# A change to a kernel

A Trainium2 kernel in raw Bass. Each change is traced through the code before it is run; then its result is given, and at the end why.

## The inputs

From the reference program:

~~~python
kernel_name = 'mk_decoder_preln_d1_seqx_r4_97a3f2'
~~~

The reference program's inputs, by name, type and shape:

~~~text
x: float32 [32, 112, 256]
ctx_1024: float32 [32, 375, 256]
L0_attn_wq: float32 [256, 8, 128]
L0_attn_wk: float32 [256, 8, 128]
L0_attn_wv: float32 [256, 8, 128]
L0_attn_wo: float32 [8, 128, 256]
L0_ffn_w1: float32 [1024, 256]
L0_ffn_b1: float32 [1024]
L0_ffn_w2: float32 [256, 1024]
L0_ffn_b2: float32 [256]
~~~

## The kernel

This version passes the check below.

~~~python
from contextlib import ExitStack
from typing import Any, NamedTuple
import numpy as np
import concourse.bass as bass
from concourse import mybir
F32 = mybir.dt.float32
F16 = mybir.dt.float16
F32R = mybir.dt.float32r
BF16 = mybir.dt.bfloat16
I16 = mybir.dt.int16
ACT = mybir.ActivationFunctionType
ALU = mybir.AluOpType
AX_X = mybir.AxisListType.X
P = 128
BANK = 512
SLOTS = 4
UNROLL = 4
LN_EPS, RMS_EPS = 1e-5, 1e-6
QK_SCALE = 1.0 / 128.0
QK_LIFT = 32.0
GELU_C0 = float(np.sqrt(2.0 / np.pi))
GELU_C1 = GELU_C0 * 0.044715
ACT_FRAC, W_FRAC = 16.0, 64.0
Q_MIN, Q_MAX = -128.0, 127.0
ROTARY_BASE = 2500
class Batch(NamedTuple):
    base: Any
    off: int
    def plus(self, d):
        return Batch(self.base, self.off + d)
    def inside(self, total):
        return not isinstance(self.base, int) or 0 <= self.base + self.off < total
    def has(self, d):
        return not isinstance(self.base, int) or self.base + self.off - d >= 0
FIRST, SECOND, THIRD = Batch(0, -1), Batch(0, 0), Batch(0, 1)
def done(j):
    return j.base + j.off + 1
def half(j, n):
    return (j.base + j.off) * 2 + n + 1
def landed(j):
    return j.base * (16 // SLOTS) + 16 * (j.off // SLOTS) + 16
def decoder_layer(nc, x, ctx_rows, wq, wk, wv, wo, w1, b1, w2, b2, tables, out):
    B, T, M = x.shape
    S = ctx_rows.shape[1]
    _, H, D = wq.shape
    HD = H * D
    F = w1.shape[0]
    MC = M // P
    FC = F // P
    SC = 3
    SP = S // SC
    HH = H // 2
    HALF = D // 2
    VW = D + 1
    OH = BANK // VW
    assert S == SC * SP and D == P and HH * T <= BANK and SP <= P and B % UNROLL == 0 and UNROLL % SLOTS == 0
    with ExitStack() as stack:
        def sb(name, shape, dt=F32):
            return stack.enter_context(nc.sbuf_tensor(name, shape, dt))
        def sem(name):
            return stack.enter_context(nc.semaphore(name))
        ident = sb("ident", [P, P])
        ident_b = sb("ident_b", [P, P], BF16)
        cos_t = sb("cos_t", [T, D])
        sin_t = sb("sin_t", [T, D])
        nhalf = sb("nhalf", [T, H])
        ln_eps = sb("ln_eps", [T, 1])
        rms_eps = sb("rms_eps", [T, H])
        w_raw = sb("w_raw", [P, MC, 3, HD])
        wqkv_hi = sb("wqkv_hi", [P, MC, 3, HD], F32R)
        wqkv_lo = sb("wqkv_lo", [P, MC, 3, HD], F32R)
        place = w_raw[:, :, :, :].rearrange("p c w n -> p (c w n)")
        wo_raw = place[:, 0:H * M].rearrange("p (h m) -> p h m", h=H)
        w1_raw = place[:, 2 * HD:4 * HD].rearrange("p (c m) -> p c m", c=FC)
        w2_raw = place[:, 4 * HD:6 * HD].rearrange("p (c f) -> p c f", c=MC)
        w1_q = place[:, 2 * HD:3 * HD].bitcast(BF16).rearrange("p (c m) -> p c m", c=FC)
        w2_q = place[:, 4 * HD:5 * HD].bitcast(BF16).rearrange("p (c f) -> p c f", c=MC)
        p_sb = place[0:T, 3 * HD:3 * HD + H * T]
        on = place[0:T, 5 * HD:6 * HD]
        wo_hi = sb("wo_hi", [P, H, M], F32R)
        wo_lo = sb("wo_lo", [P, H, M], F32R)
        w1T = sb("w1T", [P, MC, FC, P], BF16)
        w2T = sb("w2T", [P, FC, M], BF16)
        b1_raw = sb("b1_raw", [P, FC])
        b1_int = sb("b1_int", [P, FC], I16)
        b1_clip = sb("b1_clip", [P, FC])
        b1_col = sb("b1_col", [P, FC])
        b2_raw = sb("b2_raw", [T, M])
        b2_int = sb("b2_int", [T, M], I16)
        b2_clip = sb("b2_clip", [T, M])
        b2_rows = sb("b2_rows", [T, M])
        x_in = sb("x_in", [T, SLOTS, M])
        ctx_in = sb("ctx_in", [SP, 2, SC, M])
        ctx_hi = sb("ctx_hi", [SP, SC, M], F32R)
        ctx_lo = sb("ctx_lo", [SP, SC, M], F32R)
        stat = [sb(f"stat{n}", [T, 6]) for n in range(3)]
        mv = [sb(f"mv{n}", [T, 2]) for n in range(3)]
        ve = [sb(f"ve{n}", [T, 1]) for n in range(3)]
        rstd = [sb(f"rstd{n}", [T, 1]) for n in range(3)]
        wait_cell = sb("wait_cell", [1, 3])
        pool_cell = sb("pool_cell", [1, 1])
        xn1 = sb("xn1", [T, M])
        xnT_hi = sb("xnT_hi", [P, MC, T], F32R)
        xnT_lo = sb("xnT_lo", [P, MC, T], F32R)
        sq = sb("sq", [T, 2, HD])
        turn_c = sb("turn_c", [T, 2, HD])
        turn_s = sb("turn_s", [T, 2, HD])
        ss = sb("ss", [T, 2, H])
        ms = sb("ms", [T, 2, H])
        rms = sb("rms", [T, 2, H])
        qkn = sb("qkn", [T, 2, HD])
        qkT_hi = sb("qkT_hi", [P, 2, H * T], F16)
        qkT_lo = sb("qkT_lo", [P, 2, H * T], F16)
        v_sb = sb("v_sb", [T, H, VW])
        rden = sb("rden", [T, H])
        oT_hi = sb("oT_hi", [P, H, T], F32R)
        oT_lo = sb("oT_lo", [P, H, T], F32R)
        x2 = sb("x2", [T, 2, M])
        xn2 = sb("xn2", [T, M])
        xn2T = sb("xn2T", [P, MC, T])
        ctxT = sb("ctxT", [P, MC, S])
        h_sq = sb("h_sq", [SP, SC * T])
        h_t = sb("h_t", [SP, SC * T])
        g = sb("g", [SP, SC * T])
        g_hi = sb("g_hi", [SP, SC, T], F32R)
        g_lo = sb("g_lo", [SP, SC, T], F32R)
        x3 = sb("x3", [T, M])
        x3b = sb("x3b", [T, M])
        xq_int = sb("xq_int", [T, M], I16)
        xq = sb("xq", [T, M], BF16)
        xqT = sb("xqT", [P, MC, T], BF16)
        f_int = sb("f_int", [P, FC * T], I16)
        f_q = sb("f_q", [P, FC, T], BF16)
        y_all = sb("y_out", [P, SLOTS, M])
        y_out = y_all[0:T]
        w1_int = sb("w1_int", [P, FC, M], I16)
        w2_int = y_all[:, :, :].rearrange("p a m -> p (a m)").bitcast(I16).rearrange("p (c f) -> p c f", c=MC)
        psum = stack.enter_context(nc.psum_tensor("psum", [P, 8, BANK], F32))
        def bank(n, width, dt=F32):
            return psum[:, n, 0:width] if dt == F32 else psum[:, n, :].bitcast(dt)[:, 0:width]
        qT_ps, kT_ps = psum[:, 0:2, 0:HH * T], psum[:, 2:4, 0:HH * T]
        q_ps, k_ps, v_ps = psum[0:T, 4:6, :], psum[0:T, 2:4, :], psum[0:T, 0:2, :]
        s_ps = psum[0:T, 0:2, 0:HH * T]
        o_ps = psum[0:T, 4:7, 0:OH * VW]
        oT_ps = psum[:, 2:4, 0:HH * T]
        y_ps = bank(6, M)[0:T]
        xn2T_ps = bank(6, MC * T)
        h_ps = bank(7, SC * T)[0:SP]
        ctx_ps = bank(7, M)[0:T]
        xqT_ps = bank(7, MC * T, BF16)
        f_ps = psum[:, 4:6, 0:FC // 2 * T]
        f2_ps = bank(7, M)[0:T]
        ctxT_ps = psum[:, 0:2, 0:S]
        xnT_ps = bank(0, MC * T)
        table_in, wo_in, w1_in, w2_in, b_in = map(sem, ("table_in", "wo_in", "w1_in", "w2_in", "b_in"))
        qkv_in = [sem(f"w{n}{c}_in") for n in "qkv" for c in range(MC)]
        x_landed = [sem(f"x_landed{s}") for s in range(SLOTS)]
        ctx_landed = [sem(f"ctx_landed{s}") for s in range(SLOTS)]
        out_stored = [sem(f"out_stored{s}") for s in range(SLOTS)]
        ident_b_done, const_done, w_hi_done, w_lo_done, wo_done = map(sem, (
            "ident_b_done", "const_done", "w_hi_done", "w_lo_done", "wo_done"))
        w_int_done, w_q_done, wT_ready, wT_copied, b_int_done, b_clip_done, b_done = map(sem, (
            "w_int_done", "w_q_done", "wT_ready", "wT_copied", "b_int_done", "b_clip_done", "b_done"))
        xnT_ready, q_ready, k_ready, v_ready, qT_ready, kT_ready, s_ready, o_ready = map(sem, (
            "xnT_ready", "q_ready", "k_ready", "v_ready", "qT_ready", "kT_ready", "s_ready", "o_ready"))
        oT_ready, y_ready, xn2T_ready, ctxT_ready, h_ready, ctxout_ready, xqT_ready, f_ready, f2_ready = map(sem, (
            "oT_ready", "y_ready", "xn2T_ready", "ctxT_ready", "h_ready", "ctxout_ready", "xqT_ready", "f_ready", "f2_ready"))
        xnT_hi_done, q_copied, q_squared, k_copied, k_squared, v_copied, qT_hi_done, kT_hi_done = map(sem, (
            "xnT_hi_done", "q_copied", "q_squared", "k_copied", "k_squared", "v_copied", "qT_hi_done", "kT_hi_done"))
        qT_lo_done, kT_lo_done = sem("qT_lo_done"), sem("kT_lo_done")
        exp_done, p_done, oT_hi_done, xn2T_copied, ctxT_copied, h_squared, tanh_done, xqT_copied, f_int_done = map(sem, (
            "exp_done", "p_done", "oT_hi_done", "xn2T_copied", "ctxT_copied", "h_squared", "tanh_done", "xqT_copied", "f_int_done"))
        stat_done = [sem(f"stat_done{n}") for n in range(3)]
        mv_done = [sem(f"mv_done{n}") for n in range(3)]
        ve_done = [sem(f"ve_done{n}") for n in range(3)]
        rstd_done = [sem(f"rstd_done{n}") for n in range(3)]
        xn1_done, xnT_lo_done, q_summed, k_summed, q_cos_done, k_cos_done, q_sin_done, k_sin_done, q_turned, k_turned = map(sem, (
            "xn1_done", "xnT_lo_done", "q_summed", "k_summed", "q_cos_done", "k_cos_done", "q_sin_done", "k_sin_done", "q_turned", "k_turned"))
        q_ms_done, k_ms_done, q_rms_done, k_rms_done, q_normed, k_normed, rden_done, on_done = map(sem, (
            "q_ms_done", "k_ms_done", "q_rms_done", "k_rms_done", "q_normed", "k_normed", "rden_done", "on_done"))
        oT_lo_done, x2_done, xn2_done, h_u_done, g_done, x3_done = map(sem, (
            "oT_lo_done", "x2_done", "xn2_done", "h_u_done", "g_done", "x3_done"))
        g_hi_done, g_lo_done, ctx_hi_done, ctx_lo_done = map(sem, (
            "g_hi_done", "g_lo_done", "ctx_hi_done", "ctx_lo_done"))
        x3b_done, xq_int_done, xq_done, f_q_done, out_done = map(sem, (
            "x3b_done", "xq_int_done", "xq_done", "f_q_done", "out_done"))
        N_TABLES = 3
        qk_summed, qk_turned = (q_summed, k_summed), (q_turned, k_turned)
        cos_done, sin_done = (q_cos_done, k_cos_done), (q_sin_done, k_sin_done)
        qk_ms_done, qk_rms_done, qk_normed = (q_ms_done, k_ms_done), (q_rms_done, k_rms_done), (q_normed, k_normed)
        qk_copied, qk_squared = (q_copied, k_copied), (q_squared, k_squared)
        def iterations(eng, body):
            end = B - UNROLL
            for i in (FIRST, SECOND, THIRD):
                body(i)
            for n in range(2, UNROLL):
                body(Batch(0, n))
            with eng.Fori(1, end // UNROLL) as turn:
                base = eng.snap(turn * UNROLL)
                for u in range(UNROLL):
                    body(Batch(base, u))
            for n in range(end, B + 3):
                body(Batch(0, n))
        block = stack.enter_context(nc.Block())
        @block.sync
        def _(sp):
            def load_x(j):
                sp.dma_start(x_in[:, j.off % SLOTS, :], x_at(j)).then_inc(x_landed[j.off % SLOTS], 16)
            def load_ctx(j):
                sp.dma_start(ctx_in[:, j.off % 2], ctx_at(j)).then_inc(ctx_landed[j.off % SLOTS], 16)
            def x_at(j):
                return x[bass.ds(j.base + j.off, 1)].rearrange("o t m -> (o t) m")
            def ctx_at(j):
                return ctx_rows[bass.ds(j.base + j.off, 1)].rearrange("o (p c) m -> (o p) c m", c=SC)
            load_x(Batch(0, 0))
            for src, dst in ((tables[0:P, 0:P], ident[:, :]), (tables[P:P + T, 0:D], cos_t[:, :]),
                             (tables[P + T:P + 2 * T, 0:D], sin_t[:, :])):
                sp.dma_start(dst, src).then_inc(table_in, 16)
            for n, w in enumerate((wq, wk, wv)):
                for c in range(MC):
                    sp.dma_start(w_raw[:, c, n, :],
                                 w[c * P:(c + 1) * P].rearrange("p h d -> p (h d)")).then_inc(qkv_in[n * MC + c], 16)
            load_x(Batch(0, 1))
            sp.dma_start(b1_raw[:, :], b1.rearrange("(p c) -> p c", c=FC)).then_inc(b_in, 16)
            sp.dma_start(b2_raw[:, :], b2.rearrange("(o f) -> o f", o=1).broadcast_to([T, M])).then_inc(b_in, 16)
            load_ctx(Batch(0, 0))
            sp.wait_ge(w_lo_done, 3 * MC)
            sp.dma_start(w1_raw, w1.rearrange("(p c) m -> p c m", c=FC)).then_inc(w1_in, 16)
            sp.dma_start(w2_raw, w2.rearrange("(c p) f -> p c f", p=P)).then_inc(w2_in, 16)
            sp.dma_start(wo_raw, wo.rearrange("h d m -> d h m")).then_inc(wo_in, 16)
            for n in range(1, SLOTS):
                if n > 1:
                    load_x(Batch(0, n))
                else:
                    load_ctx(Batch(0, n))
            def body(i):
                b, d = i.plus(-1), i.plus(-3)
                if d.inside(B):
                    sp.wait_ge(out_done, done(d))
                    sp.dma_start(out[bass.ds(d.base + d.off, 1)].rearrange("o t m -> (o t) m"),
                                 y_out[:, d.off % SLOTS, :]).then_inc(out_stored[d.off % SLOTS], 16)
                nxt = b.plus(2)
                if b.inside(B) and nxt.inside(B):
                    sp.wait_ge(ctxT_ready, done(b))
                    sp.wait_ge(ctx_lo_done, done(b))
                    load_ctx(nxt)
                nxt = b.plus(SLOTS)
                if b.inside(B) and nxt.inside(B):
                    sp.wait_ge(x2_done, done(b))
                    load_x(nxt)
            iterations(sp, body)
            for s in range(SLOTS):
                sp.wait_ge(out_stored[s], 16 * (B // SLOTS))
        @block.gpsimd
        def _(pool):
            pool.memset(nhalf[:, :], -0.5).then_inc(const_done, 1)
            pool.memset(ln_eps[:, :], LN_EPS).then_inc(const_done, 1)
            pool.memset(rms_eps[:, :], RMS_EPS / QK_LIFT ** 2).then_inc(const_done, 1)
            pool.memset(v_sb[:, :, D:VW], 1.0).then_inc(const_done, 1)
            pool.memset(pool_cell[:, :], 0.0).then_inc(const_done, 1)
            pool.wait_ge(const_done, 5)
            pool.wait_ge(table_in, 16 * N_TABLES)
            def carry_wait():
                pool.tensor_tensor(pool_cell[:, :], pool_cell[:, :], pool_cell[:, :], ALU.mult)
            def root(n, j):
                if n < 2:
                    pool.wait_ge(mv_done[n], done(j))
                    pool.tensor_tensor(ve[n][:, :], mv[n][:, 1:2], ln_eps[:, :], ALU.add).then_inc(ve_done[n], 1)
                pool.wait_ge(ve_done[n], done(j))
                pool.tensor_tensor(rstd[n][:, :], ve[n][:, :], nhalf[:, 0:1], ALU.pow).then_inc(rstd_done[n], 1)
            def rms_root(w, j):
                pool.wait_ge(qk_summed[w], done(j))
                pool.tensor_tensor(ms[:, w, :], ss[:, w, :], rms_eps[:, :], ALU.add).then_inc(qk_ms_done[w], 1)
                pool.wait_ge(qk_ms_done[w], done(j))
                pool.tensor_tensor(rms[:, w, :], ms[:, w, :], nhalf[:, 0:H], ALU.pow).then_inc(qk_rms_done[w], 1)
            def split_g(j):
                pool.wait_ge(g_hi_done, done(j))
                pool.tensor_tensor(g_lo[:, :, :].rearrange("s c t -> s (c t)"), g[:, :],
                                   g_hi[:, :, :].rearrange("s c t -> s (c t)").bitcast(F32),
                                   ALU.subtract).then_inc(g_lo_done, 1)
            def split_ctx(j):
                pool.wait_ge(ctx_hi_done, done(j))
                pool.tensor_tensor(ctx_lo[:, :, :], ctx_in[:, j.off % 2], ctx_hi[:, :, :].bitcast(F32),
                                   ALU.subtract).then_inc(ctx_lo_done, 1)
            def add_b2(j):
                pool.wait_ge(x3_done, done(j))
                pool.tensor_tensor(x3b[:, :], x3[:, :], b2_rows[:, :], ALU.add).then_inc(x3b_done, 1)
            def mask_later_keys(j):
                pool.wait_ge(exp_done, done(j))
                carry_wait()
                p = p_sb.rearrange("k (h t) -> k h t", h=H)
                pool.affine_select(out=p, in_=p, compare_op=ALU.is_ge, fill=0.0, base=0,
                                   pattern=[[0, H], [1, T]], channel_multiplier=-1).then_inc(p_done, 1)
            def body(i):
                a, b, c, d, n, m = i, i.plus(-1), i.plus(-2), i.plus(-3), i.plus(1), i.plus(2)
                A, B_, C, D_, N, M_ = (j.inside(B) for j in (a, b, c, d, n, m))
                if i is FIRST:
                    root(0, n)
                if B_:
                    mask_later_keys(b)
                if A:
                    rms_root(0, a)
                if C:
                    split_g(c)
                if C:
                    root(2, c)
                if A:
                    rms_root(1, a)
                if B_:
                    split_ctx(b)
                if C:
                    add_b2(c)
                if B_:
                    root(1, b)
                if M_:
                    root(0, m)
            iterations(pool, body)
        @block.vector
        def _(dve):
            def fixed(out_, in_):
                return dve.tensor_scalar(out_, in_, Q_MAX, Q_MIN, ALU.min, ALU.max)
            dve.wait_ge(table_in, 16 * N_TABLES)
            dve.tensor_copy(ident_b[:, :], ident[:, :]).then_inc(ident_b_done, 1)
            def layer_stats(*norms):
                for n, rows, j in norms:
                    dve.bn_stats(stat[n][:, :], rows).then_inc(stat_done[n], 1)
                for n, rows, j in norms:
                    dve.wait_ge(stat_done[n], done(j))
                    dve.memset(wait_cell[:, n:n + 1], 0.0)
                    dve.bn_aggr(mv[n][:, :], stat[n][:, :]).then_inc(mv_done[n], 1)
                    if n == 2:
                        dve.wait_ge(mv_done[n], done(j))
                        dve.tensor_scalar(ve[n][:, :], mv[n][:, 1:2], LN_EPS, 1.0 / ACT_FRAC ** 2,
                                          ALU.add, ALU.mult).then_inc(ve_done[n], 1)
            def x_rows(j):
                return 0, x_in[:, j.off % SLOTS, :], j
            def x2_rows(j):
                return 1, x2[:, j.off % 2, :], j
            def wait_x(j):
                dve.wait_ge(x_landed[j.off % SLOTS], landed(j))
            def normalise_x(j):
                dve.wait_ge(rstd_done[0], done(j))
                dve.tensor_scalar(xn1[:, :], x_in[:, j.off % SLOTS, :], mv[0][:, 0:1], rstd[0][:, 0:1],
                                  ALU.subtract, ALU.mult).then_inc(xn1_done, 1)
            def split_xnT(j):
                dve.wait_ge(xnT_hi_done, done(j))
                dve.tensor_tensor(xnT_lo[:, :, :].rearrange("p c t -> p (c t)"), xnT_ps,
                                  xnT_hi[:, :, :].rearrange("p c t -> p (c t)").bitcast(F32),
                                  ALU.subtract).then_inc(xnT_lo_done, 1)
            def split_projection(n):
                for c in range(MC):
                    dve.wait_ge(w_hi_done, n * MC + c + 1)
                    dve.tensor_tensor(wqkv_lo[:, c, n, :], w_raw[:, c, n, :], wqkv_hi[:, c, n, :].bitcast(F32),
                                      ALU.subtract).then_inc(w_lo_done, 1)
            def clip_weights(n):
                dve.wait_ge(w_int_done, n + 1)
                fixed((w1_q, w2_q)[n], (w1_int[:, :, :], w2_int)[n]).then_inc(w_q_done, 1)
            def fixed_biases():
                dve.wait_ge(b_in, 32)
                dve.tensor_scalar(b1_int[:, :], b1_raw[:, :], W_FRAC, None, ALU.mult).then_inc(b_int_done, 1)
                dve.tensor_scalar(b2_int[:, :], b2_raw[:, :], W_FRAC, None, ALU.mult).then_inc(b_int_done, 1)
                dve.wait_ge(b_int_done, 2)
                fixed(b1_clip[:, :], b1_int[:, :]).then_inc(b_clip_done, 1)
                fixed(b2_clip[:, :], b2_int[:, :]).then_inc(b_clip_done, 1)
                dve.wait_ge(b_clip_done, 2)
                dve.tensor_scalar(b1_col[:, :], b1_clip[:, :], ACT_FRAC / W_FRAC, None, ALU.mult).then_inc(b_done, 1)
                dve.tensor_scalar(b2_rows[:, :], b2_clip[:, :], 1.0 / W_FRAC, None, ALU.mult).then_inc(b_done, 1)
            def split_wo():
                dve.wait_ge(wo_done, 1)
                dve.tensor_tensor(wo_lo[:, :, :], wo_raw, wo_hi[:, :, :].bitcast(F32), ALU.subtract).then_inc(wo_done, 1)
            def normalise_x2(j):
                dve.wait_ge(rstd_done[1], done(j))
                dve.tensor_scalar(xn2[:, :], x2[:, j.off % 2, :], mv[1][:, 0:1], rstd[1][:, 0:1],
                                  ALU.subtract, ALU.mult).then_inc(xn2_done, 1)
            def sum_squares(w, j, hs=slice(0, H)):
                dve.wait_ge(qk_squared[w], done(j))
                return dve.tensor_reduce(ss[:, w, hs], heads(sq[:, w, :])[:, hs, :], AX_X, ALU.add)
            def heads(ap):
                return ap.rearrange("t (h d) -> t h d", h=H)
            def turn_cos(w, j):
                dve.wait_ge(qk_squared[w], done(j))
                dve.tensor_tensor(turn_c[:, w, :].rearrange("t (b h d) -> t b h d", b=2, d=D),
                                  (q_ps, k_ps)[w].rearrange("t b (h d) -> t b h d", d=D),
                                  cos_t[:, :].unsqueeze(1).unsqueeze(1).broadcast_to([T, 2, HH, D]),
                                  ALU.mult).then_inc(cos_done[w], 1)
            def turn_sin(w, j):
                halves = (q_ps, k_ps)[w].rearrange("t b (h two f) -> t (b h) two f", two=2, f=HALF)[:, :, ::-1, :]
                table = sin_t[:, :].rearrange("t (two f) -> t two f", two=2).unsqueeze(1).broadcast_to([T, H, 2, HALF])
                dve.tensor_tensor(turn_s[:, w, :].rearrange("t (h two f) -> t h two f", two=2, f=HALF),
                                  halves, table, ALU.mult).then_inc(sin_done[w], 1)
            def turn(w, j):
                dve.wait_ge(cos_done[w], done(j))
                dve.wait_ge(sin_done[w], done(j))
                dve.tensor_tensor(turn_c[:, w, :], turn_c[:, w, :], turn_s[:, w, :], ALU.add).then_inc(qk_turned[w], 1)
            def normalise_k(j):
                dve.wait_ge(k_turned, done(j))
                dve.wait_ge(k_rms_done, done(j))
                dve.tensor_tensor(heads(qkn[:, 1, :]), heads(turn_c[:, 1, :]),
                                  rms[:, 1, :].unsqueeze(2).broadcast_to([T, H, D]), ALU.mult).then_inc(k_normed, 1)
            def gelu_inner(j):
                dve.wait_ge(h_squared, done(j))
                dve.scalar_tensor_tensor(out=h_t[:, :], in0=h_sq[:, :], scalar=GELU_C0, in1=h_ps,
                                         op0=ALU.add, op1=ALU.mult).then_inc(h_u_done, 1)
            def gelu_outer(j):
                dve.wait_ge(tanh_done, done(j))
                dve.scalar_tensor_tensor(out=g[:, :], in0=h_t[:, :], scalar=1.0,
                                         in1=h_ps, op0=ALU.add, op1=ALU.mult).then_inc(g_done, 1)
            def invert_sums(j):
                dve.wait_ge(o_ready, done(j))
                full = H // OH
                rest = H - full * OH
                for ps, hs, nb in ((o_ps[:, 0:full, :], slice(0, full * OH), full),
                                   (o_ps[:, full:full + 1, 0:rest * VW], slice(full * OH, H), 1)):
                    dve.reciprocal(rden[:, hs].rearrange("t (b h) -> t b h", b=nb).unsqueeze(3),
                                   ps.rearrange("t b (h e) -> t b h e", e=VW)[:, :, :, D:VW]).then_inc(rden_done, 1)
            def residual_ctx(j):
                dve.wait_ge(ctxout_ready, done(j))
                dve.scalar_tensor_tensor(out=x3[:, :], in0=ctx_ps, scalar=0.5, in1=x2[:, j.off % 2, :],
                                         op0=ALU.mult, op1=ALU.add).then_inc(x3_done, 1)
                dve.wait_ge(x3_done, done(j))
                layer_stats((2, x3[:, :], j))
            def quantise_x3(j):
                dve.wait_ge(rstd_done[2], done(j))
                dve.tensor_scalar(xq_int[:, :], x3[:, :], mv[2][:, 0:1], rstd[2][:, 0:1],
                                  ALU.subtract, ALU.mult).then_inc(xq_int_done, 1)
                dve.wait_ge(xq_int_done, done(j))
                fixed(xq[:, :], xq_int[:, :]).then_inc(xq_done, 1)
            def split_qkT(w, j):
                dve.wait_ge((qT_hi_done, kT_hi_done)[w], done(j))
                dve.tensor_tensor(qkT_lo[:, w, :].rearrange("p (b n) -> p b n", b=2), (qT_ps, kT_ps)[w],
                                  qkT_hi[:, w, :].rearrange("p (b n) -> p b n", b=2),
                                  ALU.subtract).then_inc((qT_lo_done, kT_lo_done)[w], 1)
            def split_oT(n, j):
                dve.wait_ge(oT_hi_done, half(j, n))
                hs = slice(n * HH, (n + 1) * HH)
                dve.tensor_tensor(oT_lo[:, hs, :].rearrange("p h t -> p (h t)"), oT_ps[:, n, :],
                                  oT_hi[:, hs, :].rearrange("p h t -> p (h t)").bitcast(F32),
                                  ALU.subtract).then_inc(oT_lo_done, 1)
            def clip_hidden(j):
                for n in range(2):
                    dve.wait_ge(f_int_done, half(j, n))
                    dve.tensor_scalar(f_q[:, n * FC // 2:(n + 1) * FC // 2, :].rearrange("p c t -> p (c t)"),
                                      f_int[:, n * FC // 2 * T:(n + 1) * FC // 2 * T], Q_MAX, None,
                                      ALU.min).then_inc(f_q_done, 1)
            def residual_attention(j):
                dve.wait_ge(y_ready, done(j))
                dve.tensor_tensor(x2[:, j.off % 2, :], y_ps, x_in[:, j.off % SLOTS, :], ALU.add).then_inc(x2_done, 1)
            def residual_out(j):
                dve.wait_ge(f2_ready, done(j))
                dve.wait_ge(x3b_done, done(j))
                if j.has(SLOTS):
                    dve.wait_ge(out_stored[j.off % SLOTS], landed(j.plus(-SLOTS)))
                dve.scalar_tensor_tensor(out=y_out[:, j.off % SLOTS, :], in0=f2_ps, scalar=1.0 / (ACT_FRAC * W_FRAC),
                                         in1=x3b[:, :], op0=ALU.mult, op1=ALU.add).then_inc(out_done, 1)
            def body(i):
                a, b, c, d, n, m = i, i.plus(-1), i.plus(-2), i.plus(-3), i.plus(1), i.plus(2)
                A, B_, C, D_, N, M_ = (j.inside(B) for j in (a, b, c, d, n, m))
                if B_:
                    split_qkT(0, b)
                if C:
                    normalise_x2(c)
                if B_:
                    split_qkT(1, b)
                if D_:
                    residual_out(d)
                if i is FIRST:
                    wait_x(n)
                    layer_stats(x_rows(n))
                if i is THIRD:
                    fixed_biases()
                if i is FIRST:
                    normalise_x(n)
                    split_xnT(n)
                    split_projection(0)
                    split_projection(1)
                    split_projection(2)
                if A:
                    turn_cos(0, a)
                    turn_sin(0, a)
                if N and i is not FIRST:
                    normalise_x(n)
                if C:
                    gelu_inner(c)
                if A:
                    sum_squares(0, a).then_inc(q_summed, 1)
                if i is THIRD:
                    split_wo()
                if C:
                    gelu_outer(c)
                if A:
                    turn(0, a)
                    turn_cos(1, a)
                if B_:
                    invert_sums(b)
                if A:
                    turn_sin(1, a)
                if C:
                    residual_ctx(c)
                if A:
                    sum_squares(1, a, slice(0, HH))
                if B_:
                    split_oT(0, b)
                if C:
                    quantise_x3(c)
                if A:
                    sum_squares(1, a, slice(HH, H)).then_inc(k_summed, 1)
                if i is SECOND:
                    split_xnT(n)
                    clip_weights(0)
                if B_:
                    split_oT(1, b)
                if A:
                    turn(1, a)
                if N and i is not FIRST and i is not SECOND:
                    split_xnT(n)
                if A:
                    normalise_k(a)
                if C:
                    clip_hidden(c)
                if i is SECOND:
                    clip_weights(1)
                if B_:
                    residual_attention(b)
                if M_:
                    wait_x(m)
                if B_:
                    dve.wait_ge(x2_done, done(b))
                if B_ or M_:
                    layer_stats(*([x2_rows(b)] if B_ else []), *([x_rows(m)] if M_ else []))
            iterations(dve, body)
        @block.scalar
        def _(act):
            def copy(dst, src):
                return act.activation(dst, src, ACT.Copy)
            def split_projections():
                split_xnT(Batch(0, 0))
                for n in range(3):
                    for c in range(MC):
                        act.wait_ge(qkv_in[n * MC + c], 16)
                        copy(wqkv_hi[:, c, n, :], w_raw[:, c, n, :]).then_inc(w_hi_done, 1)
            def round_weights():
                for landed_, rounded, raw in ((w1_in, w1_int[:, :, :], w1_raw), (w2_in, w2_int, w2_raw)):
                    act.wait_ge(landed_, 16)
                    act.activation(rounded, raw, ACT.Copy, scale=W_FRAC).then_inc(w_int_done, 1)
            def split_wo():
                act.wait_ge(wo_in, 16)
                copy(wo_hi[:, :, :], wo_raw).then_inc(wo_done, 1)
            def copy_wT(n):
                act.wait_ge(wT_ready, n + 1)
                dst = (w1T[:, :, :, :].rearrange("p m c f -> p m (c f)"),
                       w2T[:, :, :].rearrange("p (b c) m -> p b (c m)", b=2))[n]
                copy(dst, psum[:, 6:8, :].bitcast(BF16)).then_inc(wT_copied, 1)
            def split_qkT(w, j):
                act.wait_ge((qT_ready, kT_ready)[w], done(j))
                copy(qkT_hi[:, w, :].rearrange("p (b n) -> p b n", b=2),
                     (qT_ps, kT_ps)[w]).then_inc((qT_hi_done, kT_hi_done)[w], 1)
            def square_qk(w, j):
                act.wait_ge((q_ready, k_ready)[w], done(j))
                act.activation(sq[:, w, :].rearrange("t (b n) -> t b n", b=2), (q_ps, k_ps)[w],
                               ACT.Square, scale=1.0 / (D ** 0.5 * QK_LIFT)).then_inc(qk_squared[w], 1)
            def copy_xn2T(j):
                act.wait_ge(xn2T_ready, done(j))
                copy(xn2T[:, :, :].rearrange("p c t -> p (c t)"), xn2T_ps).then_inc(xn2T_copied, 1)
            def softmax_exp(j):
                act.wait_ge(s_ready, done(j))
                act.activation(p_sb[:, :].rearrange("k (b n) -> k b n", b=2), s_ps, ACT.Exp,
                               scale=QK_SCALE / QK_LIFT ** 2).then_inc(exp_done, 1)
            def square_h(j):
                act.wait_ge(h_ready, done(j))
                act.activation(h_sq[:, :], h_ps, ACT.Square, scale=GELU_C1 ** 0.5).then_inc(h_squared, 1)
            def tanh_h(j):
                act.wait_ge(h_u_done, done(j))
                act.activation(h_t[:, :], h_t[:, :], ACT.Tanh).then_inc(tanh_done, 1)
            def split_g(j):
                act.wait_ge(g_done, done(j))
                copy(g_hi[:, :, :].rearrange("s c t -> s (c t)"), g[:, :]).then_inc(g_hi_done, 1)
            def split_ctx(j):
                act.wait_ge(ctx_landed[j.off % SLOTS], landed(j))
                if j.has(1):
                    act.wait_ge(ctxout_ready, done(j.plus(-1)))
                copy(ctx_hi[:, :, :], ctx_in[:, j.off % 2]).then_inc(ctx_hi_done, 1)
            def copy_v(n, j):
                act.wait_ge(v_ready, half(j, n))
                copy(v_sb[:, n * HH:(n + 1) * HH, 0:D],
                     v_ps[:, n, :].rearrange("t (h d) -> t h d", d=D)).then_inc(v_copied, 1)
            def split_oT(n, j):
                act.wait_ge(oT_ready, half(j, n))
                copy(oT_hi[:, n * HH:(n + 1) * HH, :].rearrange("p h t -> p (h t)"),
                     oT_ps[:, n, :]).then_inc(oT_hi_done, 1)
            def normalise_o(n, j):
                act.wait_ge(rden_done, 2 * done(j))
                for h in range(n * HH, (n + 1) * HH):
                    last = act.activation(on[:, h * D:(h + 1) * D], o_ps[:, h // OH, (h % OH) * VW:(h % OH) * VW + D],
                                          ACT.Copy, scale=rden[:, h:h + 1])
                last.then_inc(on_done, 1)
            def normalise_q(j):
                act.wait_ge(q_turned, done(j))
                act.wait_ge(q_rms_done, done(j))
                for h in range(H):
                    last = act.activation(qkn[:, 0, h * D:(h + 1) * D], turn_c[:, 0, h * D:(h + 1) * D],
                                          ACT.Copy, scale=rms[:, 0, h:h + 1])
                last.then_inc(q_normed, 1)
            def copy_xqT(j):
                act.wait_ge(xqT_ready, done(j))
                copy(xqT[:, :, :].rearrange("p c t -> p (c t)"), xqT_ps).then_inc(xqT_copied, 1)
            def hidden(j):
                for c in range(FC):
                    if c % (FC // 2) == 0:
                        act.wait_ge(f_ready, half(j, c // (FC // 2)))
                    last = act.activation(f_int[:, c * T:(c + 1) * T],
                                          f_ps[:, c // (FC // 2), (c % (FC // 2)) * T:(c % (FC // 2) + 1) * T],
                                          ACT.Relu, bias=b1_col[:, c:c + 1], scale=1.0 / W_FRAC)
                    if c % (FC // 2) == FC // 2 - 1:
                        last.then_inc(f_int_done, 1)
            def copy_ctxT(j):
                act.wait_ge(ctxT_ready, done(j))
                copy(ctxT[:, :, :], ctxT_ps).then_inc(ctxT_copied, 1)
            def split_xnT(j):
                act.wait_ge(xnT_ready, done(j))
                copy(xnT_hi[:, :, :].rearrange("p c t -> p (c t)"), xnT_ps).then_inc(xnT_hi_done, 1)
            def body(i):
                a, b, c, d, n, m = i, i.plus(-1), i.plus(-2), i.plus(-3), i.plus(1), i.plus(2)
                A, B_, C, D_, N, M_ = (j.inside(B) for j in (a, b, c, d, n, m))
                if i is FIRST:
                    split_projections()
                if B_:
                    split_qkT(0, b)
                if i is THIRD:
                    split_wo()
                if B_:
                    split_qkT(1, b)
                if i is THIRD:
                    copy_wT(0)
                if A:
                    square_qk(0, a)
                if C:
                    copy_xn2T(c)
                if B_:
                    softmax_exp(b)
                if C:
                    square_h(c)
                if C:
                    tanh_h(c)
                if i is THIRD:
                    copy_wT(1)
                if C:
                    split_g(c)
                if A:
                    square_qk(1, a)
                if B_:
                    copy_ctxT(b)
                    normalise_o(0, b)
                    normalise_o(1, b)
                if A:
                    normalise_q(a)
                if B_:
                    split_oT(0, b)
                if A:
                    copy_v(0, a)
                if B_:
                    split_oT(1, b)
                if C:
                    copy_xqT(c)
                if N and i is not FIRST:
                    split_xnT(n)
                if A:
                    copy_v(1, a)
                if B_:
                    split_ctx(b)
                if C:
                    if isinstance(c.base, int) and c.base + c.off == 0:
                        act.wait_ge(b_done, 2)
                    hidden(c)
                if i is SECOND:
                    round_weights()
            iterations(act, body)
        @block.tensor
        def _(pe):
            def split_products(dst, pairs, first=True, last=True):
                terms = [(lh, rh) for l, r in pairs for lh, rh in ((l[0], r[0]), (l[0], r[1]), (l[1], r[0]))]
                for k, (lh, rh) in enumerate(terms):
                    product = pe.matmul(dst, lh, rh, start=first and k == 0, stop=last and k == len(terms) - 1)
                return product
            def transpose_w1():
                pe.wait_ge(ident_b_done, 1)
                pe.wait_ge(w_q_done, 1)
                for m in range(MC):
                    for c in range(FC):
                        last = pe.transpose(psum[:, 6 + m, :].bitcast(BF16)[:, c * P:(c + 1) * P],
                                            w1_q[:, c, m * P:(m + 1) * P], ident_b[:, :])
                last.then_inc(wT_ready, 1)
            def transpose_w2():
                pe.wait_ge(w_q_done, 2)
                pe.wait_ge(wT_copied, 1)
                for c in range(FC):
                    for m in range(MC):
                        at = (c % (FC // 2)) * M + m * P
                        last = pe.transpose(psum[:, 6 + c // (FC // 2), :].bitcast(BF16)[:, at:at + P],
                                            w2_q[:, m, :].rearrange("o (p c) -> o c p", c=FC)[:, c, :], ident_b[:, :])
                last.then_inc(wT_ready, 1)
            def project(w, j, ps, ready, only=None):
                for group in ([only] if only is not None else range(HD // BANK),):
                    for c in range(MC):
                        if i_first(j):
                            pe.wait_ge(w_lo_done, w * MC + c + 1)
                        for left, rights in ((xnT_hi, (wqkv_hi, wqkv_lo)), (xnT_lo, (wqkv_hi,))):
                            for n in group:
                                for right in rights:
                                    last = pe.matmul(ps[:, n, :], left[:, c, :], right[:, c, w, n * BANK:(n + 1) * BANK],
                                                     start=c == 0 and left is xnT_hi and right is wqkv_hi,
                                                     stop=c == MC - 1 and left is xnT_lo)
                    last.then_inc(ready, 1)
            def transpose_qk(w, j):
                pe.wait_ge(qk_normed[w], done(j))
                for h in range(H):
                    last = pe.transpose((qT_ps, kT_ps)[w][:, h // HH, (h % HH) * T:(h % HH + 1) * T],
                                        qkn[:, w, h * D:(h + 1) * D], ident[0:T, 0:T])
                last.then_inc((qT_ready, kT_ready)[w], 1)
            def scores(j):
                pe.wait_ge(qT_lo_done, done(j))
                pe.wait_ge(kT_lo_done, done(j))
                for h in range(H):
                    at = slice(h * T, (h + 1) * T)
                    last = split_products(s_ps[:, h // HH, (h % HH) * T:(h % HH + 1) * T],
                                          [((qkT_hi[:, 1, at], qkT_lo[:, 1, at]), (qkT_hi[:, 0, at], qkT_lo[:, 0, at]))])
                last.then_inc(s_ready, 1)
            def weigh_values(j):
                pe.wait_ge(p_done, done(j))
                pe.wait_ge(v_copied, half(j, 1))
                for h in range(H):
                    at = (h % OH) * VW
                    last = pe.matmul(o_ps[:, h // OH, at:at + VW], p_sb[:, h * T:(h + 1) * T], v_sb[:, h, :],
                                     start=h % OH == 0, stop=h % OH == OH - 1 or h == H - 1, skip_group_check=True)
                last.then_inc(o_ready, 1)
            def transpose_o(j):
                for h in range(H):
                    if h % HH == 0:
                        pe.wait_ge(on_done, half(j, h // HH))
                    last = pe.transpose(oT_ps[:, h // HH, (h % HH) * T:(h % HH + 1) * T],
                                        on[:, h * D:(h + 1) * D], ident[0:T, 0:T])
                    if h % HH == HH - 1:
                        last.then_inc(oT_ready, 1)
            def project_out(heads, j):
                if i_first(j):
                    pe.wait_ge(wo_done, 2)
                for h in heads:
                    if h % HH == 0:
                        pe.wait_ge(oT_lo_done, half(j, h // HH))
                    last = split_products(y_ps, [((oT_hi[:, h, :], oT_lo[:, h, :]), (wo_hi[:, h, :], wo_lo[:, h, :]))],
                                          first=h == 0, last=h == H - 1)
                if h == H - 1:
                    last.then_inc(y_ready, 1)
            def i_first(j):
                return isinstance(j.base, int) and j.base + j.off == 0
            def transpose_rows(dst, src, ready):
                for c in range(MC):
                    last = pe.transpose(dst[:, c * T:(c + 1) * T], src[:, c * P:(c + 1) * P], ident[0:T, 0:T])
                last.then_inc(ready, 1)
            def transpose_ctx(j):
                pe.wait_ge(ctx_landed[j.off % SLOTS], landed(j))
                for m in range(MC):
                    for c in range(SC):
                        last = pe.transpose(ctxT_ps[:, m, c * SP:(c + 1) * SP],
                                            ctx_in[:, j.off % 2, c, m * P:(m + 1) * P], ident[0:SP, 0:SP])
                last.then_inc(ctxT_ready, 1)
            def ctx_hidden(j):
                pe.wait_ge(xn2T_copied, done(j))
                pe.wait_ge(ctxT_copied, done(j))
                for c in range(SC):
                    for m in range(MC):
                        last = pe.matmul(h_ps[:, c * T:(c + 1) * T], ctxT[:, m, c * SP:(c + 1) * SP], xn2T[:, m, :],
                                         start=m == 0, stop=m == MC - 1)
                last.then_inc(h_ready, 1)
            def ctx_out(j):
                pe.wait_ge(g_lo_done, done(j))
                pe.wait_ge(ctx_lo_done, done(j))
                last = split_products(ctx_ps, [((g_hi[:, c, :], g_lo[:, c, :]), (ctx_hi[:, c, :], ctx_lo[:, c, :]))
                                               for c in range(SC)])
                last.then_inc(ctxout_ready, 1)
            def transpose_xq(j):
                pe.wait_ge(xq_done, done(j))
                for m in range(MC):
                    last = pe.transpose(xqT_ps[:, m * T:(m + 1) * T], xq[:, m * P:(m + 1) * P], ident_b[0:T, 0:T])
                last.then_inc(xqT_ready, 1)
            def hidden_units(j):
                pe.wait_ge(xqT_copied, done(j))
                for c in range(FC):
                    dst = f_ps[:, c // (FC // 2), (c % (FC // 2)) * T:(c % (FC // 2) + 1) * T]
                    for m in range(MC):
                        last = pe.matmul(dst, w1T[:, m, c, :], xqT[:, m, :], start=m == 0, stop=m == MC - 1)
                    if c % (FC // 2) == FC // 2 - 1:
                        last.then_inc(f_ready, 1)
            def out_units(j):
                for c in range(FC):
                    if c % (FC // 2) == 0:
                        pe.wait_ge(f_q_done, half(j, c // (FC // 2)))
                    last = pe.matmul(f2_ps, f_q[:, c, :], w2T[:, c, :], start=c == 0, stop=c == FC - 1)
                last.then_inc(f2_ready, 1)
            def body(i):
                a, b, c, d, n, m = i, i.plus(-1), i.plus(-2), i.plus(-3), i.plus(1), i.plus(2)
                A, B_, C, D_, N, M_ = (j.inside(B) for j in (a, b, c, d, n, m))
                if i is FIRST:
                    pe.wait_ge(table_in, 16 * N_TABLES)
                if A:
                    pe.wait_ge(xnT_lo_done, done(a))
                if B_ and i is not THIRD:
                    pe.wait_ge(v_copied, half(b, 1))
                    transpose_qk(0, b)
                    transpose_qk(1, b)
                if i is THIRD:
                    pe.wait_ge(q_sin_done, done(b))
                if A:
                    if a.has(3):
                        pe.wait_ge(f_int_done, half(a.plus(-3), 1))
                    project(0, a, q_ps, q_ready)
                if i is THIRD:
                    pe.wait_ge(v_copied, half(b, 1))
                    transpose_qk(0, b)
                    transpose_w1()
                    pe.wait_ge(k_sin_done, done(b))
                    transpose_qk(1, b)
                if D_:
                    out_units(d)
                if C:
                    pe.wait_ge(xn2_done, done(c))
                    transpose_rows(xn2T_ps, xn2, xn2T_ready)
                if B_:
                    scores(b)
                if i is THIRD:
                    transpose_w2()
                if C:
                    if c.has(1):
                        pe.wait_ge(out_done, done(c.plus(-1)))
                    ctx_hidden(c)
                if A:
                    project(1, a, k_ps, k_ready)
                if B_:
                    pe.wait_ge(exp_done, done(b))
                    transpose_ctx(b)
                if B_:
                    if A:
                        pe.wait_ge(q_sin_done, done(a))
                    if i is THIRD:
                        pe.wait_ge(wT_copied, 2)
                    weigh_values(b)
                if C:
                    ctx_out(c)
                if A:
                    if B_:
                        pe.wait_ge(ctxT_copied, done(b))
                    project(2, a, v_ps, v_ready, only=0)
                if B_:
                    if A:
                        pe.wait_ge(k_sin_done, done(a))
                    transpose_o(b)
                if A:
                    project(2, a, v_ps, v_ready, only=1)
                if N:
                    pe.wait_ge(xn1_done, done(n))
                    if A:
                        pe.wait_ge(v_copied, half(a, 0))
                    transpose_rows(xnT_ps, xn1, xnT_ready)
                if B_:
                    project_out(range(0, HH // 2), b)
                if C:
                    transpose_xq(c)
                if B_:
                    project_out(range(HH // 2, HH), b)
                if C:
                    hidden_units(c)
                if B_:
                    project_out(range(HH, H), b)
            iterations(pe, body)
def tables_of(T, D):
    half = D // 2
    freqs = np.power(np.float32(ROTARY_BASE), -np.arange(half, dtype=np.float32) / np.float32(half)).astype(np.float32)
    rad = (np.arange(T, dtype=np.float32)[:, None] * freqs[None, :]).astype(np.float32)
    cos, sin = np.cos(rad), np.sin(rad)
    rows = np.zeros((P + 2 * T, P), np.float32)
    rows[0:P] = np.eye(P, dtype=np.float32)
    rows[P:P + T] = np.concatenate([cos, cos], axis=1)
    rows[P + T:] = np.concatenate([-sin, sin], axis=1)
    return rows
def kernel(x, ctx_1024, L0_attn_wq, L0_attn_wk, L0_attn_wv, L0_attn_wo, L0_ffn_w1, L0_ffn_b1, L0_ffn_w2, L0_ffn_b2):
    from concourse import bacc
    from concourse.bass_utils import run_bass_kernel_spmd
    nc = bacc.Bacc("TRN2", target_bir_lowering=False, num_devices=1)
    given = {"x": x, "ctx_rows": ctx_1024, "wq": L0_attn_wq, "wk": L0_attn_wk, "wv": L0_attn_wv, "wo": L0_attn_wo,
             "w1": L0_ffn_w1, "b1": L0_ffn_b1, "w2": L0_ffn_w2, "b2": L0_ffn_b2,
             "tables": tables_of(x.shape[1], L0_attn_wq.shape[2])}
    arrays = {f"in_{n}": np.ascontiguousarray(a) for n, a in given.items()}
    args = [nc.dram_tensor(n, a.shape, mybir.dt.from_np(a.dtype), kind="ExternalInput").ap() for n, a in arrays.items()]
    out = nc.dram_tensor("out_y", x.shape, F32, kind="ExternalOutput").ap()
    decoder_layer(nc, *args, out)
    result = run_bass_kernel_spmd(nc, [arrays], core_ids=[0])
    return result.results[0]["out_y"]
~~~

## The check

Each version is built for the chip and then run in the instruction-level simulator with its race detector on. The run must end, and the outputs must be finite and agree with the reference within bounds. A version can fail by a data race, a semaphore race, a deadlock, NaN or inf, wrong values, a read of memory that it has not written, or a refusal by the build. The simulator fills memory that was never written with NaN and refuses most reads of bytes that still belong to an earlier tile. The race detector takes semaphore waits and drains, with what follows from them, as order. Queue order serves between TensorE's matmuls and transposes, except in the row-tile case below; on another engine it does not order a compute instruction's write after an earlier compute instruction's read, whatever the distance. It also counts as data races, when nothing orders them, two engines on one PSUM bank and 32-partition quadrant, reads included; two matmuls from different row tiles of one tiling mode into one bank and quadrant; and two Pool instructions in which different Q7 cores both read or both write the same 16 partitions, the cores being counted from each operand's start partition. A wait on an engine's compute instruction covers its earlier compute instructions. Most reads of SBUF or PSUM bytes last written under another tensor's name are refused, padding included.

## Change 1, to the kernel above

~~~diff
--- before.py
+++ after.py
@@ -297,6 +297,7 @@
                 if i is FIRST:
                     root(0, n)
                 if B_:
+                    split_ctx(b)
                     mask_later_keys(b)
                 if A:
                     rms_root(0, a)
@@ -306,8 +307,6 @@
                     root(2, c)
                 if A:
                     rms_root(1, a)
-                if B_:
-                    split_ctx(b)
                 if C:
                     add_b2(c)
                 if B_:
@@ -477,12 +476,11 @@
                 if A:
                     turn_cos(0, a)
                     turn_sin(0, a)
+                    sum_squares(0, a).then_inc(q_summed, 1)
+                if C:
+                    gelu_inner(c)
                 if N and i is not FIRST:
                     normalise_x(n)
-                if C:
-                    gelu_inner(c)
-                if A:
-                    sum_squares(0, a).then_inc(q_summed, 1)
                 if i is THIRD:
                     split_wo()
                 if C:
@@ -515,8 +513,6 @@
                     split_xnT(n)
                 if A:
                     normalise_k(a)
-                if C:
-                    clip_hidden(c)
                 if i is SECOND:
                     clip_weights(1)
                 if B_:
@@ -527,6 +523,8 @@
                     dve.wait_ge(x2_done, done(b))
                 if B_ or M_:
                     layer_stats(*([x2_rows(b)] if B_ else []), *([x_rows(m)] if M_ else []))
+                if C:
+                    clip_hidden(c)
             iterations(dve, body)
         @block.scalar
         def _(act):
@@ -593,13 +591,15 @@
                     last = act.activation(on[:, h * D:(h + 1) * D], o_ps[:, h // OH, (h % OH) * VW:(h % OH) * VW + D],
                                           ACT.Copy, scale=rden[:, h:h + 1])
                 last.then_inc(on_done, 1)
-            def normalise_q(j):
-                act.wait_ge(q_turned, done(j))
-                act.wait_ge(q_rms_done, done(j))
-                for h in range(H):
+            def normalise_q(n, j):
+                if n == 0:
+                    act.wait_ge(q_turned, done(j))
+                    act.wait_ge(q_rms_done, done(j))
+                for h in range(n * HH, (n + 1) * HH):
                     last = act.activation(qkn[:, 0, h * D:(h + 1) * D], turn_c[:, 0, h * D:(h + 1) * D],
                                           ACT.Copy, scale=rms[:, 0, h:h + 1])
-                last.then_inc(q_normed, 1)
+                if n == 1:
+                    last.then_inc(q_normed, 1)
             def copy_xqT(j):
                 act.wait_ge(xqT_ready, done(j))
                 copy(xqT[:, :, :].rearrange("p c t -> p (c t)"), xqT_ps).then_inc(xqT_copied, 1)
@@ -629,6 +629,7 @@
                     split_wo()
                 if B_:
                     split_qkT(1, b)
+                    split_ctx(b)
                 if i is THIRD:
                     copy_wT(0)
                 if A:
@@ -651,22 +652,21 @@
                     copy_ctxT(b)
                     normalise_o(0, b)
                     normalise_o(1, b)
-                if A:
-                    normalise_q(a)
                 if B_:
                     split_oT(0, b)
                 if A:
                     copy_v(0, a)
                 if B_:
                     split_oT(1, b)
+                if A:
+                    normalise_q(0, a)
                 if C:
                     copy_xqT(c)
                 if N and i is not FIRST:
                     split_xnT(n)
                 if A:
                     copy_v(1, a)
-                if B_:
-                    split_ctx(b)
+                    normalise_q(1, a)
                 if C:
                     if isinstance(c.base, int) and c.base + c.off == 0:
                         act.wait_ge(b_done, 2)
~~~

### Trace

1. The hunks, in order.
- Pool `body`: `split_ctx(b)` moves from after `rms_root(1, a)` to before `mask_later_keys(b)`. It touches `ctx_lo`, `ctx_in`, `ctx_hi`, `ctx_hi_done` and `ctx_lo_done`.
- Vector `body`: `sum_squares(0, a)` moves directly behind `turn_sin(0, a)`, and `gelu_inner(c)` now precedes `normalise_x(n)`. This touches `sq`, `ss`, `q_summed`, `h_sq`, `h_t` and bank 7.
- Vector `body`: `clip_hidden(c)` moves from before `clip_weights(1)` and `residual_attention(b)` to behind `layer_stats`. This touches `f_int`, `f_q`, `f_int_done` and `f_q_done`.
- Scalar `normalise_q` gains a half index `n`. Its waits stay in half 0 and its increment in half 1.
- Scalar `body`: `split_ctx(b)` moves from after `copy_v(1, a)` to directly behind `split_qkT(1, b)`. It waits on `ctx_landed` and `ctxout_ready` and raises `ctx_hi_done`.
- Scalar `body`: `normalise_q(0, a)` now follows `split_oT(1, b)`, and `normalise_q(1, a)` follows `copy_v(1, a)`.

2. Trip numbering. `FIRST, SECOND, THIRD = Batch(0, -1), Batch(0, 0), Batch(0, 1)`, so trips run i = -1, 0, 1, then 2 and 3 from `range(2, UNROLL)`, then the loop. At i = 1, b = 0 and c = -1, so C is false. At i = 2, a = 2, b = 1 and c = 0, which makes C true for the first time.

3. Pool `split_ctx` placement at i = 1. It waits `ctx_hi_done` ≥ 1. The Scalar engine's `split_ctx(Batch 0)` supplies that behind `split_qkT(1, b)`. Does that need the Pool's later `p_done`? `split_qkT(1, 0)` needs `kT_ready` ≥ 1, from `transpose_qk(1, b)`, which needs `k_normed` and `k_sin_done` of batch 0, both raised at i = 0. Neither depends on Pool work of trip 1, so the Pool gets past it. `ctx_lo` has no earlier reader at batch 0.

4. Vector `sum_squares(0, a)` earlier. It waits `qk_squared[0]`, which `turn_cos(0, a)` in front of it already needs, so no new wait enters. `ss[:, 0]` of batch a-1 was read by the Pool's first `rms_root` instruction. Could the write overtake that read? `normalise_q` of a-1 waited `q_rms_done`, and the Scalar engine's `square_qk(0, a)` comes after it in the stream. The wait on `q_squared` therefore covers the chain, since a wait on an engine's compute instruction covers its earlier compute instructions. The range is ordered.

5. `normalise_x(n)` behind `gelu_inner(c)`. At i = 0 and i = 1 C is false and nothing intervenes. At i = 2 `gelu_inner(0)` waits `h_squared` ≥ 1, from the Scalar `square_h(0)`. `square_h(0)` needs `h_ready`, from `ctx_hidden(0)`, which needs `xn2T_copied` and `ctxT_copied` only. None of these needs `xn1_done` of the new n, so this move by itself closes no cycle.

6. `normalise_q` in halves. The two ranges are `range(0, HH)` and `range(HH, 2 * HH)`, which together cover H heads because `HH = H // 2`. `q_normed` still rises once per batch, on the last instruction of half 1, and a wait on it covers half 0 as well. Reads of `turn_c[:, 0]` by half 1 precede the next batch's `square_qk(0)` on the Scalar queue, and `turn_cos(0)` of that batch waits `q_squared`, so the rewrite follows. At i = 0 half 1 follows `copy_v(1, 0)`, whose `v_ready` ≥ 2 comes with `project(2, a, ..., only=1)`. That product sits ahead of the tensor queue's `transpose_qk(0, b)` of the next trip, so `q_normed` arrives without a cycle.

7. `clip_hidden(c)` at the end. Its `f_int_done` comes from `hidden(c)`, fed by `hidden_units(c)`. In front of it `residual_attention(b)` waits `y_ready`, from `project_out(range(HH, H), b)`, which needs no `f_q_done`. `out_units` consumes `f_q` only on the following trip. For the overwrite of `f_q`, `f_ready(c)` comes after `out_units(d)` on the tensor queue, and TensorE completes its MATMULs in issue order as the Trainium skill states on its TensorE page, so the earlier reads are finished.

8. Scalar `split_ctx(b)` at i = 1. The line `if j.has(1)` tests 0 + 0 - 1 = -1 ≥ 0, which is false. Only `ctx_landed[0]` ≥ `landed` = 0 + 0 + 16 = 16 is waited on, and `load_ctx(Batch(0, 0))` was issued in the prologue. `copy(ctx_hi...)` runs and `ctx_hi_done` becomes 1. Trip 1 completes here.

9. Scalar `split_ctx(b)` at i = 2, b = 1. `j.has(1)` tests 1 - 1 = 0 ≥ 0, true, so the stream executes `act.wait_ge(ctxout_ready, done(j.plus(-1)))` with done(Batch(0, 0)) = 1. Who raises `ctxout_ready` to 1? The only increment is in the tensor `ctx_out(j)`, reached under `if C`. For batch 0 that is trip i = 2; trip 1 has c = -1. So the wait asks for a product of the same trip.

10. What does `ctx_out(0)` need? `pe.wait_ge(g_lo_done, done(j))`, that is 1. `g_lo_done` comes from the Pool's `split_g(0)`, which begins `pool.wait_ge(g_hi_done, done(j))`. `g_hi_done` is raised only by the Scalar `split_g(j)`: `copy(g_hi...).then_inc(g_hi_done, 1)`. In the Scalar body `split_g(c)` comes behind `softmax_exp(b)`, `square_h(c)` and `tanh_h(c)`, all of them now behind `split_ctx(b)`. The Scalar stream is therefore stopped at `ctxout_ready` ≥ 1 before it can raise `g_hi_done`.

11. Could another route supply the value? `ctxout_ready` has a single `then_inc`, no prologue increments it, and the Scalar queue is strict FIFO by the Trainium skill's TensorE page, so `split_g(0)` cannot pass the waiting copy. A second dependence closes too: g itself needs `h_squared` and `tanh_done`, both raised later on the stopped Scalar stream. The cycle is Scalar `split_ctx(1)` → tensor `ctx_out(0)` → Pool `split_g(0)` → Scalar `split_g(0)`, behind the first. In the old position, after `copy_v(1, a)`, `split_g(c)` had already been issued.

12. The other engines at that point. The Pool's moved `split_ctx(1)` waits `ctx_hi_done` ≥ 2 and never gets it. The Vector engine waits for `q_squared` of batch 2 in `turn_cos(0, 2)`, since `square_qk(0, a)` also sits behind the stop. The tensor stream stops at `ctx_hidden(0)`, short of `xn2T_copied`. All of them halt.

13. Does a race come earlier, in trips -1 to 1? The only moved write with fresh timing there is `ctx_hi` and `ctx_lo` of batch 0, with no earlier reader. The reload of slot 0 by `load_ctx(nxt)` waits `ctxT_ready` and `ctx_lo_done`, and the latter follows `ctx_hi_done`, so the Scalar read is covered. Operand shapes and engines are unchanged, which leaves no new ground for refusal.

14. Weighing. The moved reads in steps 3 to 8 are ordered. The cycle of steps 9 to 11 is met at i = 2 on every schedule, before any output is stored. The expected result is a hang with the Scalar engine waiting for `ctxout_ready` ≥ 1.

Verdict before the run: it deadlocks (chance of passing: 2 in 100).

### Result

The version deadlocked.

~~~text
DeadlockException: Deadlock detected!
simulate(): machine quiescent with 35 timeline(s) still parked — deadlock:
  core 0 I-1667: parked on SemWait { wait: SyncWait { sync_type: semaphore, id: 148, ant_name: Some("ctxout_ready"), wait_mode: sem_ge_imm, wait_value: Some(1), wait_reg: None }, receive_overhead_ns: 8 }
  core 0 I-273: parked on SemWait { wait: SyncWait { sync_type: semaphore, id: 209, ant_name: Some("ctx_hi_done"), wait_mode: sem_ge_imm, wait_value: Some(2), wait_reg: None }, receive_overhead_ns: 35 }
  core 0 I-2740: parked on SemWait { wait: SyncWait { sync_type: semaphore, id: 165, ant_name: Some("xn2T_copied"), wait_mode: sem_ge_imm, wait_value: Some(1), wait_reg: None }, receive_overhead_ns: 12 }
[cut]
~~~

## Trying a fix

Steps 9 to 11 found the Scalar stop: I-1667 waits for `ctxout_ready` ≥ 1. Step 12's Pool wait, I-273 on `ctx_hi_done` ≥ 2, is a second fault: `split_g(0)` stands behind it. Both `split_ctx` calls must follow their `split_g`.

~~~diff
--- before.py
+++ after.py
@@ -298,12 +298,13 @@
                     root(0, n)
                 if B_:
+                    mask_later_keys(b)
+                if A:
+                    rms_root(0, a)
+                if C:
+                    split_g(c)
+                if C:
+                    root(2, c)
+                if B_:
                     split_ctx(b)
-                    mask_later_keys(b)
-                if A:
-                    rms_root(0, a)
-                if C:
-                    split_g(c)
-                if C:
-                    root(2, c)
                 if A:
                     rms_root(1, a)
@@ -630,5 +631,4 @@
                 if B_:
                     split_qkT(1, b)
-                    split_ctx(b)
                 if i is THIRD:
                     copy_wT(0)
@@ -651,4 +651,5 @@
                 if B_:
                     copy_ctxT(b)
+                    split_ctx(b)
                     normalise_o(0, b)
                     normalise_o(1, b)
~~~

Both halves of `split_g(c)` are now issued before either engine asks for `ctxout_ready` or `ctx_hi_done` of the next batch, and `ctx_out(c)` needs nothing behind the Scalar wait. Both calls remain earlier than in the passing kernel. The new risk is an order that the old late places supplied by transitivity, or a fault in the moved `clip_hidden` or halved `normalise_q` that the hang hid. Their waits trace clean; no space is added. Chance of passing: 88 in 100.

The patched version passed the check.

The pass confirms the two placements together and the rest of change 1 with them; neither move was run alone, and the patched version was not run on a chip. It cures the fault: both calls follow `split_g(c)`, and the guard on `ctxout_ready` stays. Given up are the Pool's place ahead of `mask_later_keys(b)` and the Scalar place directly behind `split_qkT(1, b)`. The printed code shows no other place with this fault.

## Why change 1 failed

A wait must not precede, on its own in-order queue, an instruction that its increment needs. The rule comes from the code, with the strict FIFO of ScalarE and GpSimdE in the Trainium skill. In the passing kernel `split_g(c)` stood ahead of `split_ctx(b)` on both the Scalar and the Pool queue, which kept each wait satisfiable. A chip would hang too.

The trace in hindsight. Steps 9 to 11 decided it and hold: the trip in which batch 0's `ctx_out` runs, its chain to `g_hi_done`, and that increment standing behind the wait on one queue. One sentence of step 13 is false: `ctx_hi` and `ctx_lo` are not the only moved writes with fresh timing in trips -1 to 1, since `sum_squares(0, a)` writes `ss` earlier and `normalise_q` writes `qkn` later at i = 0 and i = 1, where A is true; steps 4 and 6 had treated those moves, and the verdict does not rest on that sentence.

The trace named no second fault: step 3 followed the Pool's moved call at i = 1 only, and step 12 took its wait at i = 2 for a consequence of the Scalar stop, though that place would hang by itself. The failing run ended at the hang, so it settled nothing about later trips for the reordered `sum_squares`, the halved `normalise_q` or the late `clip_hidden`. The patched version leaves those moves alone and passed, which closes those doubts as far as the simulator goes.

To carry over. When a stage is hoisted within a software-pipelined trip, find for each wait it carries the trip that raises the value, and check that no link of the chain sits later on the same in-order queue, on every engine where the stage moved.
